# A change to a kernel

A Trainium2 kernel in Tile. Each change is traced through the code before it is run; then its result is given, and at the end why.

## The inputs

From the reference program:

~~~python
kernel_name = 'mk_macaron_d1_jaxref_r4_75b678'
_drawn_inputs = setup_inputs
def setup_inputs(seed: int=0):
    np.random.seed(seed)
    _w = jnp.asarray
    def _L0_attn_setup():
        import jax, jax.numpy as jnp
        import numpy as np
        D_MODEL = 256
        D_K = 256
        B = 4
        T = 512
        key = jax.random.key(seed)
        k_x, k_q, k_k, k_v = jax.random.split(key, 4)
        s = 1.0 / np.sqrt(D_MODEL)
        return {'x': jax.random.normal(k_x, (B, T, D_MODEL), dtype=jnp.float32), 'Wq': jax.random.normal(k_q, (D_MODEL, D_K), dtype=jnp.float32) * s, 'Wk': jax.random.normal(k_k, (D_MODEL, D_K), dtype=jnp.float32) * s, 'Wv': jax.random.normal(k_v, (D_MODEL, D_K), dtype=jnp.float32) * s}
    _L0_attn_in = _L0_attn_setup()
    def _L0_ffn_setup():
        import jax, jax.numpy as jnp
        import numpy as np
        BLOCK = 16
        _GRID = jnp.array([0.0, 0.5, 1.0, 1.5, 2.0, 3.0, 4.0, 6.0], dtype=jnp.float32)
        _MID = jnp.array([0.25, 0.75, 1.25, 1.75, 2.5, 3.5, 5.0], dtype=jnp.float32)
        def fp4_quant_dequant(x):
            shape = x.shape
            xb = x.reshape(shape[:-1] + (shape[-1] // BLOCK, BLOCK))
            scale = jnp.max(jnp.abs(xb), axis=-1, keepdims=True) / 6.0
            scale = jnp.maximum(scale, jnp.float32(1e-12))
            xn = xb / scale
            idx = jnp.searchsorted(_MID, jnp.abs(xn))
            q = _GRID[idx] * jnp.sign(xn) * scale
            return q.reshape(shape)
        def fp4_linear(x, w):
            xq = fp4_quant_dequant(x)
            wq = fp4_quant_dequant(w)
            return jnp.einsum('bsk,nk->bsn', xq, wq)
        key = jax.random.key(seed)
        k1, k2, k3, k4 = jax.random.split(key, 4)
        H, I = (256, 704)
        x = jax.random.normal(k1, (4, 1024, H), dtype=jnp.float32)
        w_gate = jax.random.normal(k2, (I, H), dtype=jnp.float32) * 0.02
        w_up = jax.random.normal(k3, (I, H), dtype=jnp.float32) * 0.02
        w_down = jax.random.normal(k4, (H, I), dtype=jnp.float32) * 0.02
        return {'x': x, 'w_gate': w_gate, 'w_up': w_up, 'w_down': w_down}
    _L0_ffn_in = _L0_ffn_setup()
    _d = {'L0_attn_x': _L0_attn_in['x'], 'L0_attn_Wq': _L0_attn_in['Wq'], 'L0_attn_Wk': _L0_attn_in['Wk'], 'L0_attn_Wv': _L0_attn_in['Wv'], 'L0_ffn_w_gate': _L0_ffn_in['w_gate'], 'L0_ffn_w_up': _L0_ffn_in['w_up'], 'L0_ffn_w_down': _L0_ffn_in['w_down']}
    _x0 = _d['L0_attn_x']
    _d['L0_attn_x'] = jax.random.normal(jax.random.fold_in(jax.random.key(seed), 1), (4, 2048, 256), dtype=_x0.dtype)
    del _x0
    return _d
def setup_inputs(seed=0):
    import zlib
    import numpy as np
    out = dict(_drawn_inputs(seed))
    spreads = {}
    factors = {}
    for name, (base, spread) in spreads.items():
        noise = np.random.default_rng([zlib.crc32(name.encode()), seed]).standard_normal(out[name].shape)
        drawn = base * np.exp(spread * noise) if base else spread * noise
        out[name] = jnp.asarray(drawn.astype(out[name].dtype))
    for name, factor in factors.items():
        out[name] = (out[name] * factor).astype(out[name].dtype)
    return out
~~~

## The kernel

This version passes the check below.

~~~python
from contextlib import ExitStack
import concourse.bass as bass
import concourse.tile as tile
from concourse import bass_isa, mybir
from concourse._compat import with_exitstack
F32 = mybir.dt.float32
F16 = mybir.dt.float16
BF16 = mybir.dt.bfloat16
I32 = mybir.dt.int32
U16 = mybir.dt.uint16
AF = mybir.ActivationFunctionType
ALU = mybir.AluOpType
AX = mybir.AxisListType
PSUM = bass.MemoryType.PSUM
P = 128
D = 256
DF = 704
BLK = 16
XB = D // BLK
HB = DF // BLK
UH = DF // 2
G = 512
TPG = G // P
PPG = G // (2 * P)
NKD = 17
PB = 8
FILL = 1
SLACK = 2
DOWN = 2.0**-14
NUDGE = 1.0 + 3.0 * 2.0**-10
ROUND = 1.5 * 2.0**32
UPB = 1.0 + 2.0**-22
FIX = 1.0 - 2.0**-21
C6 = UPB / 6.0
CLAMP = 1e-12 * UPB
EXPO = 0x7F800000
LN2 = 0.6931471805599453
def upper(ap):
    return ap.bitcast(BF16).rearrange("p (n two) -> p n two", two=2)[:, :, 1]
@with_exitstack
def macaron(ctx: ExitStack, tc: tile.TileContext, x, wqT, wkT, wv, wgu, wdn, out):
    nc = tc.nc
    V, S, T, GP, SY = nc.vector, nc.scalar, nc.tensor, nc.gpsimd, nc.sync
    B, N, _ = x.shape
    NG = N // G
    NPR = N // (2 * P)
    const = ctx.enter_context(tc.tile_pool(name="const", bufs=1))
    wguT = const.tile([P, 2, 2, 2 * DF], F16, name="wguT")
    wdT = const.tile([P, 2, NKD, P], F16, name="wdT")
    a16 = const.tile([P, 2, 2, D], F16, name="a16")
    wv16 = const.tile([P, 2, 2, D], F16, name="wv16")
    mask = const.tile([P, P], F32, name="mask")
    mhalf = const.tile([P, 2], F32, name="mhalf")
    GP.memset(mhalf, -0.5)
    GP.memset(mask, 0.0)
    GP.affine_select(
        out=mask, in_=mask, pattern=[[-1, P]], compare_op=ALU.is_ge, fill=-3.0e38,
        base=0, channel_multiplier=1,
    )
    MX_G, MX_U, MX_D, MX_V, MX_A = range(5)
    mx = const.tile([P, 5], F32, name="mx")
    ma = const.tile([P, 5], F32, name="ma")
    eb = const.tile([P, 5], F32, name="eb")
    cw = const.tile([P, 5], F32, name="cw")
    cgu = const.tile([P, 2], F32, name="cgu")
    icu = const.tile([P, 1], F32, name="icu")
    kd = const.tile([P, 1], F32, name="kd")
    ksc = const.tile([P, 2], F32, name="ksc")
    kv = const.tile([P, 1], F32, name="kv")
    def quads(lo, hi):
        while lo < hi:
            c, p0 = divmod(lo, P)
            p1 = min(p0 + {0: 128, 32: 32, 64: 64, 96: 32}[p0], p0 + hi - lo)
            yield c, p0, p1
            lo += p1 - p0
    xp = ctx.enter_context(tc.tile_pool(name="xp", bufs=2))
    fx = ctx.enter_context(tc.tile_pool(name="fx", bufs=2))
    fh = ctx.enter_context(tc.tile_pool(name="fh", bufs=2))
    sm = ctx.enter_context(tc.tile_pool(name="sm", bufs=4))
    ps_gu = ctx.enter_context(tc.tile_pool(name="ps_gu", bufs=2, space=PSUM))
    ps_sc = ctx.enter_context(tc.tile_pool(name="ps_sc", bufs=2, space=PSUM))
    ps_o = ctx.enter_context(tc.tile_pool(name="ps_o", bufs=2, space=PSUM))
    wstack = ExitStack()
    wp = wstack.enter_context(tc.tile_pool(name="wprep", bufs=1))
    gu = wp.tile([P, 11, D], F32, name="gu")
    dn = wp.tile([P, 2, DF], F32, name="dn")
    qt = wp.tile([P, 2, D], F32, name="qt")
    kt = wp.tile([P, 2, D], F32, name="kt")
    vt = wp.tile([P, 2, D], F32, name="vt")
    gbm = wp.tile([P, 11, XB], F32, name="gbm")
    dbm = wp.tile([P, 2, HB], F32, name="dbm")
    gparts = [slice(0, 3), slice(3, 6), slice(6, 9), slice(9, 11)]
    own = const.tile([P, 2, 11], F32, name="own")
    GP.memset(own, 0.0)
    for r0 in range(0, 2 * DF, UH):
        for c, p0, p1 in quads(r0, r0 + UH):
            GP.memset(own[p0:p1, (r0 // UH) % 2, c : c + 1], 1.0)
    def load_gu():
        for c in gparts:
            SY.dma_start(gu[:, c, :], wgu.rearrange("(c p) d -> p c d", p=P)[:, c, :])
    def load_rest():
        SY.dma_start(dn, wdn.rearrange("(c p) d -> p c d", p=P))
        for t, w in ((qt, wqT), (kt, wkT), (vt, wv)):
            SY.dma_start(t, w.rearrange("(c p) d -> p c d", p=P))
    def norms(k, floor):
        GP.partition_all_reduce(ma[:, k], mx[:, k], P, bass_isa.ReduceOp.max)
        V.tensor_scalar(ma[:, k], ma[:, k], floor, None, ALU.max)
        V.tensor_scalar(eb[:, k].bitcast(I32), ma[:, k].bitcast(I32), EXPO, None, ALU.bitwise_and)
        V.tensor_scalar(cw[:, k].bitcast(I32), eb[:, k].bitcast(I32), EXPO, None, ALU.bitwise_xor)
    def block_max(bm, w, nb):
        V.tensor_reduce(
            bm, w.rearrange("p r (k b) -> p r b k", b=nb), AX.X, ALU.max, apply_absolute_value=True
        )
    def quantise(w, bm, rsc, nr, nb, parts, dst, done):
        sx = wp.tile([P, nr, nb], F32, name=f"wsx{nb}")
        inv = wp.tile([P, nr, nb], F32, name=f"winv{nb}")
        f = wp.tile([P, nr, nb * BLK], F16, name=f"wf{nb}")
        V.tensor_scalar(sx, bm, C6, CLAMP, ALU.mult, ALU.max)
        for r in parts:
            V.reciprocal(inv[:, r, :], sx[:, r, :])
            n = r.stop - r.start
            rk = lambda ap: ap[:, r, :].rearrange("p r (k b) -> p r k b", b=nb)
            flat = lambda ap: ap[:, r, :].rearrange("p r n -> p (r n)")
            bc = lambda ap: ap[:, r, None, :].to_broadcast([P, n, BLK, nb])
            V.tensor_tensor(rk(w), rk(w), bc(inv), ALU.mult)
            S.activation(flat(f), upper(flat(w)), AF.Copy, scale=DOWN * NUDGE)
            fr = flat(f).bitcast(U16)
            V.tensor_scalar(fr, fr, ROUND, ROUND, ALU.add, ALU.subtract)
        V.tensor_tensor(sx, sx, rsc, ALU.mult)
        V.tensor_scalar(sx, sx, 2.0**24, None, ALU.mult)
        for r in parts:
            n = r.stop - r.start
            rk = lambda ap: ap[:, r, :].rearrange("p r (k b) -> p r k b", b=nb)
            bc = lambda ap: ap[:, r, None, :].to_broadcast([P, n, BLK, nb])
            V.tensor_tensor(rk(w), rk(f), bc(sx), ALU.mult)
            S.copy(dst[:, r, 0, :], w[:, r, :])
            ins = V.tensor_tensor(dst[:, r, 1, :], w[:, r, :], dst[:, r, 0, :], ALU.subtract)
            done(r)
        return ins
    def prepare_gu():
        rmx = wp.tile([P, 2, 11], F32, name="rmx")
        for c in gparts:
            block_max(gbm[:, c, :], gu[:, c, :], XB)
        V.tensor_reduce(rmx[:, 1, :], gbm, AX.X, ALU.max)
        V.tensor_tensor(rmx[:, 0, :], rmx[:, 1, :], own[:, 0, :], ALU.mult)
        V.tensor_tensor(rmx[:, 1, :], rmx[:, 1, :], own[:, 1, :], ALU.mult)
        V.tensor_reduce(mx[:, 0:2], rmx, AX.X, ALU.max)
        norms(slice(MX_G, MX_U + 1), 6.0 * CLAMP)
        V.tensor_scalar(cgu, eb[:, 0:2], 2.0**-20 * FIX, None, ALU.mult)
        V.reciprocal(icu, cgu[:, 1:2])
        V.tensor_scalar(icu, icu, CLAMP, None, ALU.mult)
        rsc = wp.tile([P, 11], F32, name="rsc")
        V.tensor_scalar(rsc, own[:, 1, :], cw[:, 1:2], None, ALU.mult)
        V.scalar_tensor_tensor(rsc, own[:, 0, :], cw[:, 0:1], rsc, ALU.mult, ALU.add)
        gn = wp.tile([P, 11, 2, D], F16, name="gn")
        def done(r):
            for c in range(r.start, r.stop):
                SY.dma_start_transpose(
                    wguT[:, :, :, c * P : (c + 1) * P].rearrange("p a b t -> p (a b) t"),
                    gn[:, c, :, :].rearrange("p a d -> p (a d)"),
                )
        return quantise(gu, gbm, rsc[:, :, None].to_broadcast([P, 11, XB]), 11, XB, gparts, gn, done)
    def prepare_dn():
        block_max(dbm, dn, HB)
        V.tensor_reduce(mx[:, MX_D : MX_D + 1], dbm, AX.XY, ALU.max)
        norms(slice(MX_D, MX_D + 1), 6.0 * CLAMP)
        V.tensor_tensor(kd, cgu[:, 1:2], eb[:, MX_D : MX_D + 1], ALU.mult)
        V.tensor_scalar(kd, kd, 2.0**-21 * FIX, None, ALU.mult)
        dq = wp.tile([P, 2, 2, DF], F16, name="dq")
        tail = DF - 5 * P
        def done(r):
            m = r.start
            de = wp.tile([P, 2, P], F16, name="de", bufs=2)
            for a in range(2):
                S.copy(de[:, a, :tail], dq[:, m, a, 5 * P :])
                S.copy(de[:, a, tail:], dq[:, m, a, : P - tail])
            SY.dma_start_transpose(wdT[:, m, 0:5, :], dq[:, m, 0, : 5 * P])
            SY.dma_start_transpose(wdT[:, m, 5:10, :], dq[:, m, 1, : 5 * P])
            SY.dma_start_transpose(wdT[:, m, 10:12, :], de.rearrange("p a t -> p (a t)"))
            SY.dma_start_transpose(wdT[:, m, 12:17, :], dq[:, m, 0, P - tail :])
        rsc = cw[:, MX_D : MX_D + 1, None].to_broadcast([P, 2, HB])
        quantise(dn, dbm, rsc, 2, HB, [slice(0, 1), slice(1, 2)], dq, done)
    def prepare_attn():
        at = wp.tile([P, 2, D], F32, name="at")
        for m in range(2):
            pa = ps_o.tile([P, 512], F32, name="po")
            for c in range(2):
                T.matmul(pa[:, :D], qt[:, c, m * P : (m + 1) * P], kt[:, c, :], start=c == 0, stop=c == 1)
            S.copy(at[:, m, :], pa[:, :D])
        V.tensor_reduce(mx[:, MX_V : MX_V + 1], vt, AX.XY, ALU.max, apply_absolute_value=True)
        V.tensor_reduce(mx[:, MX_A : MX_A + 1], at, AX.XY, ALU.max, apply_absolute_value=True)
        norms(slice(MX_V, MX_A + 1), 1e-30)
        V.tensor_scalar(ksc[:, 0:1], eb[:, MX_A : MX_A + 1], 2.0**-21, None, ALU.mult)
        V.tensor_scalar(ksc[:, 1:2], eb[:, MX_A : MX_A + 1], -(2.0**-21), None, ALU.mult)
        V.tensor_scalar(kv, eb[:, MX_V : MX_V + 1], 2.0**-6, None, ALU.mult)
        c13 = wp.tile([P, 2], F32, name="c13")
        V.tensor_scalar(c13, cw[:, MX_V : MX_A + 1], 2.0**12, None, ALU.mult)
        for w16, w, k in ((wv16, vt, 0), (a16, at, 1)):
            S.activation(w16[:, 0, :, :], w, AF.Copy, scale=c13[:, k : k + 1])
            V.scalar_tensor_tensor(w16[:, 1, :, :], w, c13[:, k : k + 1], w16[:, 0, :, :], ALU.mult, ALU.subtract)
    def layernorm(xt, sums, pre):
        nm = sm.tile([P, 2], F32, name=f"{pre}nm")
        sq = sm.tile([P, 2], F32, name=f"{pre}sq")
        xc = fx.tile([P, 2, D], F32, name="xc", bufs=4)
        junk = fx.tile([P, D], BF16, name=f"{pre}junk", bufs=1)
        S.activation(nm, sums, AF.Copy, scale=-1.0 / D)
        for j in range(2):
            S.activation(xc[:, j, :], xt[:, j, :], AF.Identity, bias=nm[:, j : j + 1])
            S.activation(junk, xc[:, j, :], AF.Square, accum_out=sq[:, j : j + 1])
        ve = sm.tile([P, 2], F32, name=f"{pre}ve")
        rs = sm.tile([P, 2], F32, name=f"{pre}rs")
        r2 = sm.tile([P, 2], F32, name=f"{pre}r2")
        GP.tensor_scalar(ve, sq, 1.0 / D, 1e-5, ALU.mult, ALU.add)
        GP.tensor_tensor(rs, ve, mhalf, ALU.pow)
        GP.tensor_tensor(r2, rs, rs, ALU.mult)
        GP.tensor_tensor(r2, r2, ve, ALU.mult)
        GP.tensor_scalar(r2, r2, -0.5, 1.5, ALU.mult, ALU.add)
        GP.tensor_tensor(rs, rs, r2, ALU.mult)
        return xc, rs
    def ffn_x(xc, rs):
        bm = sm.tile([P, 2, XB], F32, name="xbm")
        V.tensor_reduce(
            bm, xc.rearrange("p j (k b) -> p j b k", b=XB), AX.X, ALU.max, apply_absolute_value=True
        )
        sx = sm.tile([P, 2, XB], F32, name="xs")
        inv = sm.tile([P, 2, XB], F32, name="xinv")
        sh = sm.tile([P, 2, XB], BF16, name="xsh")
        sl = sm.tile([P, 2, XB], F16, name="xsl")
        rb = rs[:, :, None].to_broadcast([P, 2, XB])
        V.tensor_tensor(sx, bm, rb, ALU.mult)
        V.tensor_scalar(sx, sx, C6, CLAMP, ALU.mult, ALU.max)
        V.reciprocal(inv, sx)
        V.tensor_tensor(inv, inv, rb, ALU.mult)
        S.activation(sh, sx, AF.Copy, scale=2.0**23)
        V.scalar_tensor_tensor(sl, sx, 2.0**23, sh, ALU.mult, ALU.subtract)
        xk = xc.rearrange("p j (k b) -> p j k b", b=XB)
        V.tensor_tensor(xk, xk, inv[:, :, None, :].to_broadcast([P, 2, BLK, XB]), ALU.mult)
        f = fx.tile([P, 2, D], F16, name="xf")
        fl = f.rearrange("p j d -> p (j d)")
        S.activation(fl, upper(xc.rearrange("p j d -> p (j d)")), AF.Copy, scale=DOWN * NUDGE)
        V.tensor_scalar(fl.bitcast(U16), fl.bitcast(U16), ROUND, ROUND, ALU.add, ALU.subtract)
        q = fx.tile([P, 2, 2, BLK, XB], F16, name="xq", bufs=1)
        gk = f.rearrange("p j (k b) -> p j k b", b=XB)
        for a, sc in ((0, sh), (1, sl)):
            V.tensor_tensor(q[:, :, a], gk, sc[:, :, None, :].to_broadcast([P, 2, BLK, XB]), ALU.mult)
        qT = fx.tile([P, 8, P], F16, name="xqT")
        SY.dma_start_transpose(qT, q.rearrange("p j h k b -> p (j h k b)"))
        return qT
    def ffn_gu(qT):
        h = fh.tile([P, 2, DF], F32, name="h")
        for j in range(2):
            for u in range(2):
                pu = ps_gu.tile([P, 2, 512], F32, name="pu")
                for s in range(2):
                    c0 = (2 * u + s) * UH
                    for c in range(2):
                        for a in range(2):
                            T.matmul(
                                pu[:, s, :UH], qT[:, 4 * j + c, :], wguT[:, a, c, c0 : c0 + UH],
                                start=c == 0 and a == 0, stop=False,
                            )
                    for c in range(2):
                        T.matmul(
                            pu[:, s, :UH], qT[:, 4 * j + 2 + c, :], wguT[:, 0, c, c0 : c0 + UH],
                            start=False, stop=c == 1,
                        )
                sg = fh.tile([P, UH], F32, name="sg")
                silu(S.activation(sg, pu[:, 0, :UH], AF.Silu, scale=cgu[:, 0:1]))
                V.tensor_tensor(h[:, j, u * UH : (u + 1) * UH], sg, pu[:, 1, :UH], ALU.mult)
        return h
    def ffn_h(h):
        bm = sm.tile([P, 2, HB], F32, name="hbm")
        sx = sm.tile([P, 2, HB], F32, name="hs")
        inv = sm.tile([P, 2, HB], F32, name="hinv")
        sh = sm.tile([P, 2, HB], BF16, name="hsh")
        sl = sm.tile([P, 2, HB], F16, name="hsl")
        mt = sm.tile([P, 1], F32, name="hmt")
        et = sm.tile([P, 1], F32, name="het")
        pt = sm.tile([P, 1], F32, name="hpt")
        V.tensor_reduce(bm, h.rearrange("p j (k b) -> p j b k", b=HB), AX.X, ALU.max, apply_absolute_value=True)
        V.tensor_scalar(sx, bm, C6, icu, ALU.mult, ALU.max, accum_out=mt)
        V.reciprocal(inv, sx)
        hk = h.rearrange("p j (k b) -> p j k b", b=HB)
        V.tensor_tensor(hk, hk, inv[:, :, None, :].to_broadcast([P, 2, BLK, HB]), ALU.mult)
        V.tensor_scalar(et.bitcast(I32), mt.bitcast(I32), EXPO, None, ALU.bitwise_and)
        V.tensor_scalar(pt.bitcast(I32), et.bitcast(I32), EXPO, None, ALU.bitwise_xor)
        S.activation(pt, pt, AF.Copy, scale=2.0**22)
        S.activation(sh, sx, AF.Copy, scale=pt)
        V.scalar_tensor_tensor(sl, sx, pt, sh, ALU.mult, ALU.subtract)
        S.activation(et, et, AF.Copy, scale=kd)
        f = fh.tile([P, 2, DF], F16, name="hf", bufs=1)
        fl = f.rearrange("p j n -> p (j n)")
        S.activation(fl, upper(h.rearrange("p j n -> p (j n)")), AF.Copy, scale=DOWN * NUDGE)
        V.tensor_scalar(fl.bitcast(U16), fl.bitcast(U16), ROUND, ROUND, ALU.add, ALU.subtract)
        q = fh.tile([P, 2, 2, BLK, HB], F16, name="hq", bufs=1)
        gk = f.rearrange("p j (k b) -> p j k b", b=HB)
        for a, sc in ((0, sh), (1, sl)):
            V.tensor_tensor(q[:, :, a], gk, sc[:, :, None, :].to_broadcast([P, 2, BLK, HB]), ALU.mult)
        hT = fh.tile([P, 2, 11, P], F16, name="hT")
        for j in range(2):
            SY.dma_start_transpose(hT[:, j, :, :], q[:, j].rearrange("p h k b -> p (h k b)"))
        return hT, et
    chunks = [(i, i) for i in range(5)] + [(i, 5 + i) for i in range(5)]
    chunks += [(5, 10), (5, 11)] + [(6 + i, 12 + i) for i in range(5)]
    def ffn_down(hT, et, xt, sums):
        for j in range(2):
            po = ps_o.tile([P, 512], F32, name="po")
            for n, (a, b) in enumerate(chunks):
                T.matmul(
                    po[:, :D].rearrange("p (m o) -> p m o", m=2), hT[:, j, a, :], wdT[:, :, b, :],
                    start=n == 0, stop=n == NKD - 1,
                )
            V.scalar_tensor_tensor(
                xt[:, j, :], po[:, :D], et, xt[:, j, :], ALU.mult, ALU.add, accum_out=sums[:, j : j + 1]
            )
    def attn_x(xc, rs, h0, xT):
        r11 = sm.tile([P, 2], F32, name="r11")
        GP.tensor_scalar(r11, rs, 2.0**11, None, ALU.mult)
        xs = fx.tile([P, 2, 2, D], F16, name="xs", bufs=1)
        for j in range(2):
            S.activation(xs[:, j, 0, :], xc[:, j, :], AF.Copy, scale=r11[:, j : j + 1])
            V.scalar_tensor_tensor(
                xs[:, j, 1, :], xc[:, j, :], r11[:, j : j + 1], xs[:, j, 0, :], ALU.mult, ALU.subtract
            )
            t = h0 + j
            SY.dma_start_transpose(
                xT[:, :, :, t * P : (t + 1) * P].rearrange("p a b t -> p (a b) t"),
                xs[:, j].rearrange("p a d -> p (a d)"),
            )
    def attn_vy(h0, xT, vv, y16):
        for t in range(h0, h0 + 2):
            pv = ps_o.tile([P, 512], F32, name="po")
            for n, (xh, wh) in enumerate(((0, 0), (0, 1), (1, 0))):
                for c in range(2):
                    T.matmul(
                        pv[:, :D], xT[:, xh, c, t * P : (t + 1) * P], wv16[:, wh, c, :],
                        start=n == 0 and c == 0, stop=n == 2 and c == 1,
                    )
            S.activation(vv[:, t, 0, :D], pv[:, :D], AF.Copy, scale=2.0**-18)
            V.scalar_tensor_tensor(vv[:, t, 1, :D], pv[:, :D], 2.0**-18, vv[:, t, 0, :D], ALU.mult, ALU.subtract)
        cols = slice(h0 * P, (h0 + 2) * P)
        py = ps_o.tile([P, 2, D], F32, name="po")
        for m in range(2):
            for n, (ah, xh) in enumerate(((0, 0), (0, 1), (1, 0))):
                for c in range(2):
                    T.matmul(
                        py[:, m, :], a16[:, ah, c, m * P : (m + 1) * P], xT[:, xh, c, cols],
                        start=n == 0 and c == 0, stop=n == 2 and c == 1,
                    )
        S.activation(y16[:, 0], py, AF.Copy, scale=2.0**-18)
        V.scalar_tensor_tensor(y16[:, 1], py, 2.0**-18, y16[:, 0], ALU.mult, ALU.subtract)
    def attn_scores(q, j, xts, y16):
        L = (q + 1) * P
        sc = ap_.tile([P, N], F32, name="sc")
        mc = sm.tile([P, NG + 1], F32, name="mc")
        k = 0
        for s0 in range(0, L, G):
            w = min(G, L - s0)
            ps = ps_sc.tile([P, 512], F32, name="ps")
            for n, (yh, xh) in enumerate(((0, 0), (0, 1), (1, 0))):
                for dc in range(2):
                    T.matmul(
                        ps[:, :w], y16[:, yh, dc, j * P : (j + 1) * P], xts[s0 // G][:, xh, dc, :w],
                        start=n == 0 and dc == 0, stop=n == 2 and dc == 1,
                    )
            f = w if s0 + w < L else w - P
            if f:
                V.tensor_scalar(
                    sc[:, s0 : s0 + f], ps[:, :f], 1.0, None, ALU.mult, ALU.max, accum_out=mc[:, k : k + 1]
                )
                k += 1
            if f < w:
                V.tensor_tensor_reduce(
                    sc[:, L - P : L], ps[:, f:w], mask, 1.0, -3.0e38, ALU.add, ALU.max, accum_out=mc[:, k : k + 1]
                )
                k += 1
        nb = sm.tile([P, 1], F32, name="nb")
        mr = mc[:, 0:1]
        if k > 1:
            mr = sm.tile([P, 1], F32, name="mr")
            V.tensor_reduce(mr, mc[:, :k], AX.X, ALU.max)
        V.tensor_scalar(nb, mr, ksc[:, 1:2], 15.0 * LN2, ALU.mult, ALU.add)
        return sc, nb
    def attn_exp(q, sc, nb):
        L = (q + 1) * P
        softexp(S.activation(sc[:, :L], sc[:, :L], AF.Exp, bias=nb, scale=ksc[:, 0:1]))
        pTs = []
        for s0 in range(0, L // P, PB):
            n = min(PB, L // P - s0)
            pp = ap_.tile([P, 2, PB * P], F16, name="pp", bufs=2)
            pT = ap_.tile([P, 2, PB, P], F16, name="pT", bufs=4)
            es = sc[:, s0 * P : (s0 + n) * P]
            S.copy(pp[:, 0, : n * P], es)
            V.tensor_tensor(pp[:, 1, : n * P], es, pp[:, 0, : n * P], ALU.subtract)
            if n == PB:
                SY.dma_start_transpose(pT.rearrange("p a s q -> p (a s) q"), pp.rearrange("p a s -> p (a s)"))
            else:
                for hl in range(2):
                    SY.dma_start_transpose(pT[:, hl, :n, :], pp[:, hl, : n * P])
            pTs.append(pT)
        return pTs
    def attn_pv(q, pTs, vvs, xt, sums):
        nblk = q + 1
        po = ps_o.tile([P, 512], F32, name="po")
        for s in range(nblk):
            v = vvs[s // TPG]
            pT = pTs[s // PB]
            sb = s % TPG
            i = s % PB
            T.matmul(po[:, : D + 1], pT[:, 0, i, :], v[:, sb, 0, : D + 1], start=s == 0, stop=False)
            T.matmul(po[:, :D], pT[:, 0, i, :], v[:, sb, 1, :D], start=False, stop=False)
            T.matmul(po[:, : D + 1], pT[:, 1, i, :], v[:, sb, 0, : D + 1], start=False, stop=s == nblk - 1)
        rc = sm.tile([P, 1], F32, name="rc")
        V.reciprocal(rc, po[:, D : D + 1])
        V.tensor_tensor(rc, rc, kv, ALU.mult)
        V.scalar_tensor_tensor(xt, po[:, :D], rc, xt, ALU.mult, ALU.add, accum_out=sums)
    last = {"silu": None, "exp": [None] * SLACK}
    def nosync(ins, before):
        if before is not None:
            tc.add_manual_dep(
                ins.ins, before.ins.name,
                mybir.DependencyInfo(mybir.DependencyClass.NoSync, mybir.DependencyReason.DATA),
                reason="activation tables",
            )
    def silu(ins):
        nosync(ins, last["exp"][-SLACK])
        last["silu"] = ins
    def softexp(ins):
        nosync(ins, last["silu"])
        last["exp"].append(ins)
    prs = [(b, p) for b in range(B) for p in range(NPR)]
    nn = len(prs)
    xt, s1, s2, y16s, ln1, lna, ln2, qT1, qT2, h1, h2, hT1, hT2, scs, pTs, xts, vvs = ({} for _ in range(17))
    def rows(ap, n):
        b, p = prs[n]
        return ap[b, p * 2 * P : (p + 1) * 2 * P, :].rearrange("(j p) d -> p j d", p=P)
    def load(n):
        xt[n] = xp.tile([P, 2, D], F32, name="xt", bufs=12)
        SY.dma_start(xt[n], rows(x, n))
    def ln_first(n):
        s0 = sm.tile([P, 2], F32, name="s0")
        junk = fx.tile([P, D], BF16, name="xjunk", bufs=1)
        for j in range(2):
            S.activation(junk, xt[n][:, j, :], AF.Copy, accum_out=s0[:, j : j + 1])
        ln1[n] = layernorm(xt[n], s0, "f")
    def down1(n):
        s1[n] = sm.tile([P, 2], F32, name="s1")
        ffn_down(*hT1.pop(n), xt[n], s1[n])
    def lnattn(n):
        k = n // PPG
        if n % PPG == 0:
            xts[k] = kvp.tile([P, 2, 2, G], F16, name="xT")
            vvs[k] = kvp.tile([P, TPG, 2, D + 2], F16, name="vv")
            GP.memset(vvs[k][:, :, 0, D : D + 1], 1.0)
        attn_x(*layernorm(xt[n], s1[n], "a"), (n % PPG) * 2, xts[k])
    def vy(n):
        k = n // PPG
        y16s[n] = ap_.tile([P, 2, 2, 2 * P], F16, name="y16")
        attn_vy((n % PPG) * 2, xts[k], vvs[k], y16s[n])
    def ks(n):
        b, p = prs[n]
        return [b * NG + i for i in range(p // PPG + 1)]
    def scores(n, j):
        q = 2 * prs[n][1] + j
        scs[n, j] = attn_scores(q, j, [xts[k] for k in ks(n)], y16s[n])
    def exps(n, j):
        pTs[n, j] = attn_exp(2 * prs[n][1] + j, *scs.pop((n, j)))
    def pv(n, j):
        if j == 0:
            s2[n] = sm.tile([P, 2], F32, name="s2")
        attn_pv(2 * prs[n][1] + j, pTs.pop((n, j)), [vvs[k] for k in ks(n)], xt[n][:, j, :], s2[n][:, j : j + 1])
    def down2(n):
        s3 = sm.tile([P, 2], F32, name="s3")
        ffn_down(*hT2.pop(n), xt[n], s3)
        SY.dma_start(rows(out, n), xt[n])
    def at(n, f, *a):
        if 0 <= n < nn:
            f(n, *a)
    def x1(n):
        qT1[n] = ffn_x(*ln1.pop(n))
    def x2(n):
        qT2[n] = ffn_x(*ln2.pop(n))
    def gu1(n):
        h1[n] = ffn_gu(qT1.pop(n))
    def gu2(n):
        h2[n] = ffn_gu(qT2.pop(n))
    def hh1(n):
        hT1[n] = ffn_h(h1.pop(n))
    def hh2(n):
        hT2[n] = ffn_h(h2.pop(n))
    def lnlast(n):
        ln2[n] = layernorm(xt[n], s2[n], "g")
    f1 = iter(range(nn))
    def f1_step():
        m = next(f1, None)
        if m is None:
            return
        at(m + 2, load)
        at(m + 1, ln_first)
        gu1(m)
        hh1(m)
        at(m - 1, down1)
        at(m + 1, x1)
        if m == nn - 1:
            down1(m)
    load(0)
    load_gu()
    load(1)
    load_rest()
    ln_first(0)
    x1(0)
    with tc.issue_after(prepare_gu().ins):
        next(f1)
        load(2)
        ln_first(1)
        gu1(0)
        x1(1)
        prepare_dn()
        hh1(0)
        f1_step()
        prepare_attn()
    wstack.close()
    kvp = ctx.enter_context(tc.tile_pool(name="kvp", bufs=5))
    ap_ = ctx.enter_context(tc.tile_pool(name="ap", bufs=2))
    for n in range(-1, nn + 4):
        at(n, scores, 0)
        at(n - 2, x2)
        f1_step()
        at(n, exps, 0)
        at(n - 1, pv, 1)
        at(n - 3, down2)
        at(n + 1, lnattn)
        at(n + 1, vy)
        at(n, scores, 1)
        at(n - 1, lnlast)
        at(n - 2, gu2)
        if n < FILL:
            f1_step()
        at(n, exps, 1)
        at(n - 2, hh2)
        at(n, pv, 0)
def _blocked(a, axis):
    import numpy as np
    a = np.moveaxis(np.asarray(a), axis, -1)
    s = a.shape
    a = a.reshape(s[:-1] + (s[-1] // BLK, BLK)).swapaxes(-1, -2).reshape(s)
    return np.ascontiguousarray(np.moveaxis(a, -1, axis))
def _unblocked(a):
    import numpy as np
    s = a.shape
    return np.ascontiguousarray(a.reshape(s[:-1] + (BLK, s[-1] // BLK)).swapaxes(-1, -2).reshape(s))
def layout(L0_attn_x, L0_attn_Wq, L0_attn_Wk, L0_attn_Wv, L0_ffn_w_gate, L0_ffn_w_up, L0_ffn_w_down):
    import numpy as np
    wg = _blocked(_blocked(L0_ffn_w_gate, 0), 1)
    wu = _blocked(_blocked(L0_ffn_w_up, 0), 1)
    return {
        "x": _blocked(L0_attn_x, 2),
        "wqT": np.ascontiguousarray(_blocked(L0_attn_Wq, 0).T),
        "wkT": np.ascontiguousarray(_blocked(L0_attn_Wk, 0).T),
        "wv": _blocked(_blocked(L0_attn_Wv, 0), 1),
        "wgu": np.concatenate([wg[:UH], wu[:UH], wg[UH:], wu[UH:]]),
        "wdn": _blocked(_blocked(L0_ffn_w_down, 0), 1),
    }
def kernel(**inputs):
    import concourse.bacc as bacc
    from concourse.bass_utils import run_bass_kernel_spmd
    arrays = layout(**inputs)
    nc = bacc.Bacc("TRN2", target_bir_lowering=False, num_devices=1)
    aps = {k: nc.dram_tensor(k, a.shape, F32, kind="ExternalInput").ap() for k, a in arrays.items()}
    out = nc.dram_tensor("out", arrays["x"].shape, F32, kind="ExternalOutput").ap()
    with tile.TileContext(nc, schedule_with_timeline_sim=True) as tc:
        macaron(tc, out=out, **aps)
    r = run_bass_kernel_spmd(nc, [arrays], core_ids=[0])
    return _unblocked(r.results[0]["out"])
~~~

## The check

Each version is built for the chip and then run in the instruction-level simulator with its race detector on. The run must end, and the outputs must be finite and agree with the reference within bounds. A version can fail by a data race, a semaphore race, a deadlock, NaN or inf, wrong values, a read of memory that it has not written, or a refusal by the build. The simulator fills memory that was never written with NaN and refuses most reads of bytes that still belong to an earlier tile. Tile gives a tile its slot at its first write; tiles of one tag take their slots in the order in which the code first writes them, while other ready work may be reordered; a deadlock over slots is found when the kernel is built. The race detector takes semaphore waits and drains, with what follows from them, as order. Queue order serves between TensorE's matmuls and transposes, except in the row-tile case below; on another engine it does not order a compute instruction's write after an earlier compute instruction's read, whatever the distance. It also counts as data races, when nothing orders them, two engines on one PSUM bank and 32-partition quadrant, reads included; two matmuls from different row tiles of one tiling mode into one bank and quadrant; and two Pool instructions in which different Q7 cores both read or both write the same 16 partitions, the cores being counted from each operand's start partition. A wait on an engine's compute instruction covers its earlier compute instructions. Most reads of SBUF or PSUM bytes last written under another tensor's name are refused, padding included.

## Change 1, to the kernel above

~~~diff
--- before.py
+++ after.py
@@ -24,7 +24,7 @@
 PPG = G // (2 * P)
 NKD = 17
 PB = 8
-FILL = 1
+FILL = 2
 SLACK = 2
 DOWN = 2.0**-14
 NUDGE = 1.0 + 3.0 * 2.0**-10
@@ -296,7 +296,7 @@
         gk = f.rearrange("p j (k b) -> p j k b", b=HB)
         for a, sc in ((0, sh), (1, sl)):
             V.tensor_tensor(q[:, :, a], gk, sc[:, :, None, :].to_broadcast([P, 2, BLK, HB]), ALU.mult)
-        hT = fh.tile([P, 2, 11, P], F16, name="hT")
+        hT = fh.tile([P, 2, 11, P], F16, name="hT", bufs=3)
         for j in range(2):
             SY.dma_start_transpose(hT[:, j, :, :], q[:, j].rearrange("p h k b -> p (h k b)"))
         return hT, et
@@ -455,7 +455,7 @@
         attn_x(*layernorm(xt[n], s1[n], "a"), (n % PPG) * 2, xts[k])
     def vy(n):
         k = n // PPG
-        y16s[n] = ap_.tile([P, 2, 2, 2 * P], F16, name="y16")
+        y16s[n] = ap_.tile([P, 2, 2, 2 * P], F16, name="y16", bufs=3)
         attn_vy((n % PPG) * 2, xts[k], vvs[k], y16s[n])
     def ks(n):
         b, p = prs[n]
@@ -522,18 +522,18 @@
     wstack.close()
     kvp = ctx.enter_context(tc.tile_pool(name="kvp", bufs=5))
     ap_ = ctx.enter_context(tc.tile_pool(name="ap", bufs=2))
-    for n in range(-1, nn + 4):
+    for n in range(-2, nn + 4):
         at(n, scores, 0)
         at(n - 2, x2)
         f1_step()
         at(n, exps, 0)
         at(n - 1, pv, 1)
-        at(n - 3, down2)
-        at(n + 1, lnattn)
-        at(n + 1, vy)
+        at(n + 2, lnattn)
+        at(n + 2, vy)
         at(n, scores, 1)
         at(n - 1, lnlast)
         at(n - 2, gu2)
+        at(n - 3, down2)
         if n < FILL:
             f1_step()
         at(n, exps, 1)
~~~

### Trace

1. The hunks, in order.
 - `FILL` goes from 1 to 2, which sets how many trips call `f1_step` twice.
 - `hT` gets `bufs=3`, up from 2. Each slot is 2·11·128·2 = 5632 B.
 - `y16` gets `bufs=3`, up from 2. Each slot is 2048 B.
 - The loop starts at -2. `lnattn` and `vy` run at n+2, and `down2` moves below `vy`, `scores(n,1)`, `lnlast` and `gu2`. Among the tags touched: `xT`, `vv`, `xc`, `po`, `xt`.

2. Space, in bytes per partition:
 - const 24992, xp 24576, fx 20480
 - fh 11264+2816+2816+5632+16896 = 39424
 - sm 4·2816 = 11264
 - kvp 5·(4096+4128) = 41120
 - ap 16384+8192+16384+6144 = 47104

 The sum is 208960. The Trainium skill's SBUF page gives about 208 KiB usable, which is 212992. It fits, with about 4 KB spare. `wprep` is closed before kvp and ap open, and it needs only about 55 KB above 120736.

3. Are three `y16` slots enough? In trip n, `vy(n+2)` comes before `scores(n,1)`, so pairs n, n+1 and n+2 are live. The new tile takes the slot of n-1, whose last reader `scores(n-1,1)` was in trip n-1. Three suffice.

4. Do five kvp slots suffice? N = 2048 gives NPR = 8, PPG = 2, nn = 32. Group 5 is first needed by `lnattn(10)` in trip 8 and takes group 0's slot. Group 0's last reader is `pv(7,1)`, written earlier in trip 8 by `at(n - 1, pv, 1)`. Group 9 in trip 16 likewise follows `pv(15,1)`. This closes.

5. Is `s1` ready for `lnattn(n+2)`? The prologue uses m = 0 and 1. Trip -2 runs m = 2 (`down1(1)`) before `lnattn(0)`, then m = 3. Trip -1 runs 4 and 5, trip 0 runs 6 and 7, trip 1 runs 8 and 9. From trip 2 there is one call, with m = n+8. `down1` is then at n+7, well ahead of n+2. This closes, but the lead has grown: under the old code m was n+5.

6. What does that lead do to `xt`, with `bufs=12`? `at(m + 2, load)` loads pair n+10 in trip n. Trip 2 (m = 10) runs `load(12)`, the thirteenth tile, which needs tile 0's slot. Tile 0 is read and written until `down2(0)`, with its `SY.dma_start(rows(out, n), xt[n])`, in trip 3. Under the old numbers `load(12)` fell in trip 5, after `down2(0)` in trip 3. So the load is now written before the release it needs. A late load alone is only a delay if `down2(0)` can go ahead without it.

7. Can it? Trip 3 in code order: `f1_step` with m = 11 calls `ln_first(12)`, whose sums read `xt[12]` and whose `layernorm` then writes an `xc`. Next come `pv(2,1)`, `lnattn(5)`, `vy(5)`, and further down `down2(0)`.
 - `lnattn(5)` allocates its own `xc`. The tag is one name for all three layernorms (`name="xc", bufs=4`), so its first write follows that of `ln_first(12)`.
 - `vy(5)` reads the `xT` columns that `lnattn(5)` makes, and writes three `po` tiles.
 - `down2(0)` writes `po` through `ffn_down`, and its first `po` follows those of `vy(5)` in tag order.

8. The chain is: `load(12)` needs `down2(0)` finished; `down2(0)` needs the `po` turn after `vy(5)`; `vy(5)` needs `lnattn(5)`; that needs the `xc` turn after `ln_first(12)`; that needs `load(12)`. It is a cycle. Would the old position of `down2`, above `lnattn`, have put its `po` before `vy`? Yes, so the move closes the loop. Reordering other ready work cannot open it, since every link is a data dependence, a slot release or tag order.

9. `hT`, shared by `hT1` and `hT2`: in trip n, `hh1` adds a tile before `down1` drops one, and `hT2(n-3)` waits until `down2`. Tiles n+7, n+8 and n-3 make three. The third slot holds the third tile.

10. Weighing: space, `y16`, kvp, `hT` and `s1` close. The cycle through `xt`, `xc` and `po` first appears at `load(12)` and does not depend on timing. The forecast is a slot deadlock found when the kernel is built.

Verdict before the run: it deadlocks (chance of passing: 5 in 100).

### Result

The version deadlocked.

~~~text
DeadlockException: Deadlock detected!
Tile xt_2476 (needed by I-2477, InstDMACopy from kernel.py::439) is waiting for a slot of tag 'xt' (without tag= or offset=, a tile's tag is its name) of pool 'xp' (bufs=12); all of that tag's slots are held by xt_1053, xt_126, xt_1290, xt_132, xt_1478, xt_1740, xt_1947, xt_2235, xt_246, xt_430, xt_637, xt_877.
Tile vv_6019 (needed by I-6020, InstMemset from kernel.py::454) is waiting for a slot of tag 'vv' (without tag= or offset=, a tile's tag is its name) of pool 'kvp' (bufs=5); all of that tag's slots are held by vv_1662, vv_2677, vv_3687, vv_4833, vv_814.
Tile anm_5437 (needed by I-5441, InstActivation from kernel.py::206) is waiting for a slot of tag 'anm' (without tag= or offset=, a tile's tag is its name) of pool 'sm' (bufs=4); all of that tag's slots are held by anm_3151, anm_3689, anm_4251, anm_4835.
If the tiles on a line above must be live at the same time, raise bufs= for their tag or give some of them another tag.
  line 571, in kernel: with tile.TileContext(nc, schedule_with_timeline_sim=True) as tc:
~~~

## Trying a fix

Steps 6 to 8 found it: `xt_2476` is `load(12)`, queued behind 12 held `xt` slots; `vv_6019` and `anm_5437` are later `lnattn` tiles stuck behind it. `FILL = 2` makes 14 pairs live. With the start at -2, `FILL = 0` keeps two double trips and needs 12.

~~~diff
--- before.py
+++ after.py
@@ -25,5 +25,5 @@
 NKD = 17
 PB = 8
-FILL = 2
+FILL = 0
 SLACK = 2
 DOWN = 2.0**-14
~~~

From trip 0, m is n+6, so `load(n+8)` meets pairs n-3 to n+7: exactly 12 `xt` tiles. `s1` needs four, n+2 to n+5, in steady state. Its one excess, `down1(31)` in trip 25, occurs in the first kernel too, in trip 26, and reordering lets `anm` free it. Space stays at 208960 B; two more `xt` slots would exceed the usable space, about 212,800 B. The risk is the zero margin in `xt`, but every wait on it points backwards in the code. Chance of passing: 87 in 100.

The patched version passed the check.

The pass confirms that the shorter lead removes the cycle, with the moved `down2`, the -2 start and the third `hT` and `y16` slots kept; the patched version was not run on a chip. The patch cures the fault for the check. It gives up `FILL = 2`: `f1_step` leads by m = n+6, not n+8. `xt` has no slot to spare, and the pass does not prove each kept hunk alone.

## Why change 1 failed

By the stated check, tiles of one tag are first written in code order; so a load that needs a slot deadlocks the build if its release stands, through other tags, behind work on that load. The message names neither `xc` nor `po`: those links follow from the code and the tag order, and the moved `down2` makes the `po` link by putting its `po` tiles after those of `vy`. Before the change, `load(12)` fell in trip 5, after `down2(0)` in trip 3, and the steady state had 11 pairs live for 12 slots.

On a chip. The build stops while the instructions are being ordered, so no program exists and nothing reaches a chip.

The trace in hindsight. The forecast was right, for the right cause. Steps 6 to 8 decided it. The message bears out the `xt` wait, and its held `anm` tiles, by their order those of pairs 5 to 8, place the stop at `lnattn(5)`, as step 7 has it. The patched version keeps the moved `down2`, the three-slot `hT` and `y16`, and the -2 start, so together they do no harm at the shorter lead. Steps 7 and 8 do not mention the waits on `vv` and `anm`, which follow from the stall.

To carry over. When a change runs a producer further ahead or moves the releasing stage later, find the trip where the load passes `bufs`, then check whether the release sits behind, through shared tags such as `xc` and `po`, work that needs that load.
